# A change to a kernel

A Trainium2 kernel in raw Bass for eight cores. Each change is traced through the code before it is run; then its result is given, and at the end why.

## The inputs

From the reference program:

~~~python
kernel_name = 'mk_seq_postln_d1_jaxref_r8_d8bcbc'
_drawn_inputs = setup_inputs
def setup_inputs(seed: int=0):
    np.random.seed(seed)
    _w = jnp.asarray
    def _L0_attn_setup():
        import jax, jax.numpy as jnp
        import numpy as np
        NUM_HEADS = 16
        key = jax.random.key(seed)
        ks = jax.random.split(key, 5)
        B, S, D = (2, 256, 128)
        q = jax.random.normal(ks[0], (B, S, D), dtype=jnp.float32)
        k = jax.random.normal(ks[1], (B, S, D), dtype=jnp.float32)
        v = jax.random.normal(ks[2], (B, S, D), dtype=jnp.float32)
        in_w = jax.random.normal(ks[3], (3 * D, D), dtype=jnp.float32) * 0.02
        qkv_bias = jnp.zeros((3 * D,), dtype=jnp.float32)
        out_w = jax.random.normal(ks[4], (D, D), dtype=jnp.float32) * 0.02
        out_b = jnp.zeros((D,), dtype=jnp.float32)
        return {'q': q, 'k': k, 'v': v, 'in_w': in_w, 'qkv_bias': qkv_bias, 'out_w': out_w, 'out_b': out_b}
    _L0_attn_in = _L0_attn_setup()
    def _L0_ffn_setup():
        import jax, jax.numpy as jnp
        import numpy as np
        DIM = 128
        HIDDEN = 384
        SCALE = 1.0 / 127.0
        def _dequant(w_int, dtype):
            return w_int.astype(dtype) * jnp.asarray(SCALE, dtype)
        key = jax.random.key(seed)
        k_x, k_g, k_u, k_d = jax.random.split(key, 4)
        x = jax.random.normal(k_x, (4, 256, DIM), dtype=jnp.float32)
        w_gate = jax.random.randint(k_g, (HIDDEN, DIM), -127, 128, dtype=jnp.int32)
        w_up = jax.random.randint(k_u, (HIDDEN, DIM), -127, 128, dtype=jnp.int32)
        w_down = jax.random.randint(k_d, (DIM, HIDDEN), -127, 128, dtype=jnp.int32)
        return {'x': x, 'w_gate': w_gate, 'w_up': w_up, 'w_down': w_down}
    _L0_ffn_in = _L0_ffn_setup()
    _d = {'L0_attn_q': _L0_attn_in['q'], 'L0_attn_k': _L0_attn_in['k'], 'L0_attn_v': _L0_attn_in['v'], 'L0_attn_in_w': _L0_attn_in['in_w'], 'L0_attn_qkv_bias': _L0_attn_in['qkv_bias'], 'L0_attn_out_w': _L0_attn_in['out_w'], 'L0_attn_out_b': _L0_attn_in['out_b'], 'L0_ffn_w_gate': _L0_ffn_in['w_gate'], 'L0_ffn_w_up': _L0_ffn_in['w_up'], 'L0_ffn_w_down': _L0_ffn_in['w_down']}
    _x0 = _d['L0_attn_q']
    _d['L0_attn_q'] = jax.random.normal(jax.random.fold_in(jax.random.key(seed), 1), (8, 512, 128), dtype=_x0.dtype)
    del _x0
    return _d
def setup_inputs(seed=0):
    import zlib
    import numpy as np
    out = dict(_drawn_inputs(seed))
    spreads = {'L0_attn_qkv_bias': (0.0, 0.1), 'L0_attn_out_b': (0.0, 0.1)}
    factors = {'L0_attn_in_w': 8.0}
    for name, (base, spread) in spreads.items():
        noise = np.random.default_rng([zlib.crc32(name.encode()), seed]).standard_normal(out[name].shape)
        drawn = base * np.exp(spread * noise) if base else spread * noise
        out[name] = jnp.asarray(drawn.astype(out[name].dtype))
    for name, factor in factors.items():
        out[name] = (out[name] * factor).astype(out[name].dtype)
    return out
~~~

## The kernel

This version passes the check below. Parts that the changes do not touch are left out, as marked.

~~~python
from contextlib import ExitStack
import numpy as np
import concourse.bass as bass
from concourse import mybir
from concourse.bass_utils import run_bass_kernel_spmd
ALU = mybir.AluOpType
ACT = mybir.ActivationFunctionType
AX = mybir.AxisListType
F32 = mybir.dt.float32
BF16 = mybir.dt.bfloat16
I32 = mybir.dt.int32
NCORES = 8
P = 128
S = 512
D = 128
H = 16
HD = D // H
HID = 384
C = HID // P
J = 4
G = H // J
HALVES = 2
HALF = S // HALVES
NT = HALF // P
KT = S // P
UNITS = HALVES * G
TILES = NT * J
PAIRS = H // 2
SLOTS = 8
SHIFT_SLOTS = 2
WIDE_FROM = (UNITS - 2) * TILES
Q_PART, K_PART = (0, 0, 0, 1, 1, 2), (0, 1, 2, 0, 1, 0)
Q_SLOT, K_SLOT = (2, 5, 7), (2, 3, 4)
PARTS = 3
HEAD_ROWS = HD * SLOTS
SHIFT_ROWS = 2 * TILES
OROWS = 32
BANKS = 3
LEAD, GROWTH = 12, 5
DIRECT = (0,)
SPREAD_AT, FILL, WARM_STEPS = 9, 3, (1, 4)
SHIFT_AT, KEEP_SHIFT_AT, LAST_SHIFT_AT = 3, 1, 1
KEEP_AT, TURN_AT, FINISH_AT = 3, 6, 7
EPS = 1e-5
WEIGHT_SCALE = 1.0 / 127.0
SCORE_SCALE = 1.0 / float(HD) ** 0.5
TWO_ONES = float(np.uint32(0x3F803F80).view(np.float32))
WQ, WK, BIAS_Q, BIAS_K, ONES, FIRST = 0, P, 2 * P, 2 * P + 1, 2 * P + 2, 2 * P + 3
WV, WO, V_BIAS, IDENT, O_BIAS, LATER = 0, P, 2 * P, 3 * P, 4 * P, 4 * P + 1
def build_program():
    nc = bass.Bass("TRN2", target_bir_lowering=False)
    first_in = nc.dram_tensor("first_in", [P, FIRST], F32, kind="ExternalInput").ap()
    xT_in = nc.dram_tensor("xT_in", [P, S], F32, kind="ExternalInput").ap()
    later_in = nc.dram_tensor("later_in", [P, LATER], F32, kind="ExternalInput").ap()
    pick_in = nc.dram_tensor("pick_in", [P, 2, 2, PARTS, P], BF16, kind="ExternalInput").ap()
    ffn_in = nc.dram_tensor("ffn_in", [P, 3, HID], I32, kind="ExternalInput").ap()
    out = nc.dram_tensor("out", [S, D], F32, kind="ExternalOutput").ap()
    out_rows = out.rearrange("(h t p) d -> h p t d", h=HALVES, p=P)
    with ExitStack() as ctx:
        def sb(name, shape, dt=F32):
            return ctx.enter_context(nc.sbuf_tensor(name, shape, dt))
        def sem(name):
            return ctx.enter_context(nc.semaphore(name))
# ... lines 64 to 67 left out
        w_int = sb("w_int", [P, 3, HID], I32)
        w_ffn = sb("w_ffn", [P, 3, HID])
        eps = sb("eps", [P, NT])
        minus_half = sb("minus_half", [P, NT])
        q_rest, k_rest = sb("q_rest", [P, S]), sb("k_rest", [P, S])
        q_parts, k_parts = sb("q_parts", [P, SLOTS, S], BF16), sb("k_parts", [P, SLOTS, S], BF16)
# ... lines 74 to 76 left out
        primer = sb("primer", [P, 5])
        v_rows = sb("v_rows", [P, KT, P])
        v_ones = sb("v_ones", [P, G, KT, J, OROWS])
        neg_max = sb("neg_max", [P, 2, 2, TILES // 2])
        ident_bf = sb("ident_bf", [P, P], BF16)
# ... lines 82 to 85 left out
        o_raw = sb("o_raw", [P, 2, HALF])
        recip = sb("recip", [P, 2, NT, J])
        o_rows = sb("o_rows", [P, HALVES, NT, P])
        oT = sb("oT", [P, HALVES, HALF])
        xT_biased = sb("xT_biased", [P, S])
        x1, result = (sb(name, [P, HALVES, NT, P]) for name in ("x1", "result"))
        norm1, norm2 = ([sb(f"{name}{k}", [P, HALVES, NT, *width]) for name, width in
                         (("stats", (6,)), ("mean_var", (2,)), ("var_eps", ()), ("rstd", ()))] for k in (1, 2))
        x1T = sb("x1T", [P, HALVES, HALF])
        silu = sb("silu", [P, HALVES, C, HALF])
        hidden = sb("hidden", [P, HALVES, C, HALF])
        ps_a = ctx.enter_context(nc.psum_tensor("ps_a", [P, BANKS, S], F32))
        ps_b = ctx.enter_context(nc.psum_tensor("ps_b", [P, BANKS, S], F32))
        ps_o = ctx.enter_context(nc.psum_tensor("ps_o", [P, S], F32))
        ps_m = ctx.enter_context(nc.psum_tensor("ps_m", [P, S], F32))
# ... lines 101 to 115 left out
        k_filled = [sem(f"k_filled{p}") for p in range(PAIRS)]
        shift_filled = [sem(f"shift_filled{u}") for u in range(UNITS)]
        v_kept, v_filled = sem("v_kept"), sem("v_filled")
        w_scaled, x_bias_added = sem("w_scaled"), sem("x_bias_added")
        a_scored, a_reduced = sem("a_scored"), sem("a_reduced")
        max_split, shift_turned, shift_kept = sem("max_split"), sem("shift_turned"), sem("shift_kept")
        ident_made, spread_set = sem("ident_made"), sem("spread_set")
        b_scored, exp_done, pv_done = sem("b_scored"), sem("exp_done"), sem("pv_done")
        o_kept, o_turned, recip_made, o_rows_made = sem("o_kept"), sem("o_turned"), sem("recip_made"), sem("o_rows_made")
        rows_turned, rows_kept, out_made = sem("rows_turned"), sem("rows_kept"), sem("out_made")
        stats1, stats2, mv1, mv2 = sem("stats1"), sem("stats2"), sem("mv1"), sem("mv2")
        var1, var2, rstd1, rstd2 = sem("var1"), sem("var2"), sem("rstd1"), sem("rstd2")
        std1, std2 = sem("std1"), sem("std2")
        x1_made, x1T_made, x1T_kept = sem("x1_made"), sem("x1T_made"), sem("x1T_kept")
        gate_made, up_made, silu_done = sem("gate_made"), sem("up_made"), sem("silu_done")
        hidden_done, down_made = sem("hidden_done"), sem("down_made")
        result_made, stored = sem("result_made"), sem("stored")
        ident = later[:, IDENT:IDENT + P]
        y1 = ps_a[:, 0, 0:P], ps_a[:, 1, 0:P]
        y2 = (ps_a[:, 2, 0:P], ps_a[:, 2, P:2 * P]), y1
        gate_banks = ps_b[:, 0, :], ps_b[:, 1, :], ps_b[:, 2, :]
        up_banks = tuple(bank[:, HALF:2 * HALF] for bank in gate_banks), (ps_o[:, 0:HALF], ps_m[:, 0:HALF], ps_b[:, 0, HALF:2 * HALF])
        def b_bank(m):
            if m < WIDE_FROM or (m - WIDE_FROM) % (BANKS + 1) < BANKS:
                return ps_b[:, m % BANKS if m < WIDE_FROM else (m - WIDE_FROM) % (BANKS + 1), :]
            return ps_a[:, BANKS - 1, :]
        def b_bank_free(m):
            if m < WIDE_FROM + BANKS:
                return exp_done, m - BANKS + 1
            return (a_reduced, UNITS * TILES) if m == WIDE_FROM + BANKS else (exp_done, m - BANKS)
        def place(u):
            return divmod(u, G)
        def head(g, j):
            return (J * g + j) // 2, j % 2
        def scored_by(m):
            return min(UNITS * TILES, LEAD + m + min(m, GROWTH))
        block = ctx.enter_context(nc.Block())
        @block.sync
        def _(sp):
# ... lines 155 to 158 left out
            def fill_q(half, p):
                sp.dma_start(q_stack[:, half, p // 2, p % 2, :],
                             q_parts[2 * HD * p:2 * HD * (p + 1), :, HALF * half:HALF * (half + 1)]
                             ).then_inc(q_filled[half][p], 16)
            def fill_k(p):
                sp.dma_start(k_stack[:, p, :], k_parts[2 * HD * p:2 * HD * (p + 1), :, :]).then_inc(k_filled[p], 16)
            def fill_shift(u):
                half, g = place(u)
                sp.wait_ge(shift_kept, u)
                sp.dma_start(q_stack[0:P:HEAD_ROWS // 2, half, g, :, :].rearrange("c j s -> c (j s)"),
                             shift_parts[:, u % 2, :]).then_inc(shift_filled[u], 16)
# ... lines 170 to 193 left out
        def _(pe):
            pe.wait_ge(warm_set, 1)
            def keep_warm_in(bank, count):
                for _ in range(count):
                    pe.matmul(bank, warm[:, 0:P], warm[:, :], start=True, stop=True)
# ... lines 199 to 244 left out
            def score_b(m):
                u, b = divmod(m, TILES)
                (half, g), (kp, j) = place(u), divmod(b, J)
                p, hh = head(g, j)
                rows = slice(HEAD_ROWS * hh, HEAD_ROWS * (hh + 1))
                if b == 0:
                    pe.wait_ge(shift_filled[u], 2 if u in DIRECT else 16)
                if m >= BANKS:
                    pe.wait_ge(*b_bank_free(m))
                else:
                    pe.wait_ge(*((k_rested, 1), (k_rested, 2), (q_rested, 1))[m])
                for i in range(2):
# ... lines 257 to 259 left out
                last.then_inc(b_scored, 1)
            def weigh_values(u, kt):
                half, g = place(u)
                kp, i = divmod(kt, 2)
                if i == 0:
                    pe.wait_ge(exp_done, TILES * u + J * (kp + 1))
                if kt == 0:
                    pe.wait_ge(v_filled, g + 1)
                    if u == 0:
                        pe.wait_ge(q_rested, 2)
                    else:
                        pe.wait_ge(o_kept, u)
                for j in range(J):
                    last = pe.matmul(ps_o[OROWS * j:OROWS * (j + 1), 0:HALF], v_ones[:, g, kt, j, :],
                                     probs[:, u % 2, kp, j, HALF * i:HALF * (i + 1)], start=(kt == 0), stop=(kt == KT - 1))
                if i == 1:
                    last.then_inc(pv_done, 1)
            def turn_shift(u, free):
                pe.wait_ge(max_split, 2 * u + 2)
                pe.wait_ge(*free)
                if u in DIRECT:
                    for n in range(TILES // 2):
                        last = pe.matmul(ps_m[:, P * n:P * (n + 1)], max_spread[:, n, :], ident_bf[:, :],
                                         start=True, stop=True)
                else:
                    last = pe.matmul(ps_m[0:SHIFT_ROWS, 0:P], max_parts[:, u % 2, :, :, :]
                                     .rearrange("p h c n -> p (h c n)"), ident_bf[:, :], start=True, stop=True)
                last.then_inc(shift_turned, 1)
            def turn_outputs(u, free):
                pe.wait_ge(o_kept, u + 1)
                pe.wait_ge(*free)
                for t in range(NT):
                    last = pe.transpose(ps_m[:, t * P:(t + 1) * P], o_raw[:, u % 2, t * P:(t + 1) * P], ident)
                last.then_inc(o_turned, 1)
            def turn_rows(half, free):
                pe.wait_ge(o_rows_made, G * (half + 1))
                pe.wait_ge(*free)
                for t in range(NT):
                    last = pe.transpose(ps_m[:, t * P:(t + 1) * P], o_rows[:, half, t, :], ident)
                last.then_inc(rows_turned, 1)
            def residual_in(half, free):
                pe.wait_ge(x_bias_added, 1)
                pe.wait_ge(*free)
                for t in range(NT):
                    at = HALF * half + P * t
                    pe.matmul(y1[t], xT_biased[:, at:at + P], ident, start=True, stop=False)
            def project_out(half):
                pe.wait_ge(rows_kept, half + 1)
                for t in range(NT):
                    last = pe.matmul(y1[t], oT[:, half, t * P:(t + 1) * P], later[:, WO:WO + P], start=False, stop=True)
                last.then_inc(out_made, 1)
            def turn_x1(half, free):
                pe.wait_ge(x1_made, half + 1)
                pe.wait_ge(*free)
                for t in range(NT):
                    last = pe.transpose(ps_m[:, t * P:(t + 1) * P], x1[:, half, t, :], ident)
                last.then_inc(x1T_made, 1)
            def gate(half, c, free):
                pe.wait_ge(x1T_kept, half + 1)
                pe.wait_ge(w_scaled, 3)
                pe.wait_ge(*free)
                pe.matmul(gate_banks[c][:, 0:HALF], w_ffn[:, 0, c * P:(c + 1) * P], x1T[:, half, :],
                          start=True, stop=True).then_inc(gate_made, 1)
            def up(half, c, *free):
                for bank_free in free:
                    pe.wait_ge(*bank_free)
                pe.matmul(up_banks[half][c], w_ffn[:, 1, c * P:(c + 1) * P], x1T[:, half, :],
                          start=True, stop=True).then_inc(up_made, 1)
            def x1_in(half, t):
                pe.matmul(y2[half][t], ident, x1[:, half, t, :], start=True, stop=False)
            def down(half, c, t):
                pe.wait_ge(hidden_done, C * half + c + 1)
                last = pe.matmul(y2[half][t], hidden[:, half, c, t * P:(t + 1) * P],
                                 w_ffn[:, 2, c * P:(c + 1) * P], start=False, stop=(c == C - 1))
                if (c, t) == (C - 1, NT - 1):
                    last.then_inc(down_made, 1)
            for n in range(LEAD):
# ... lines 337 to 339 left out
                if n < LEAD - 1:
                    keep_warm_in(ps_b[:, BANKS - 1, :], 1 if n else 2)
                if n == SPREAD_AT:
                    pe.wait_ge(ident_made, 1)
                    turn_shift(0, (v_kept, 1))
            keep_warm_in(ps_b[:, BANKS - 1, :], FILL)
            pe.wait_ge(q_rested, 2)
            for m in range(UNITS * TILES):
                u, s = divmod(m, TILES)
                for n in range(scored_by(m), scored_by(m + 1)):
                    if WARM_STEPS[0] <= m < WARM_STEPS[1]:
                        keep_warm_in(ps_o[:, :], 1)
                    score_a(n)
                score_b(m)
                if s == 0 and u >= 1:
                    for kt in (0, 1):
                        weigh_values(u - 1, kt)
                if (u, s) == (G + 2, 1):
                    residual_in(0, (a_reduced, UNITS * TILES))
                if (u, s) == (G + 2, 2):
                    project_out(0)
                if (u, s) == (UNITS - 1, 1):
                    turn_x1(0, (o_rows_made, UNITS - 2))
                if s == (SHIFT_AT if u < G + 2 else LAST_SHIFT_AT) and u + 1 < UNITS:
                    turn_shift(u + 1, (shift_filled[0], 2) if u == 0 else (shift_kept, 1) if u == 1 else (o_rows_made, u - 1))
                if s == 3 and u >= 1:
                    for kt in (2, 3):
                        weigh_values(u - 1, kt)
                if (u, s) == (G + 1, 3):
                    turn_rows(0, (shift_kept, u + 1))
                if s == TURN_AT and 1 <= u < UNITS - 1:
                    turn_outputs(u - 1, (rows_kept, 1) if u == G + 1 else (shift_kept, u + 1))
            residual_in(1, (x1_made, 1))
            turn_outputs(UNITS - 2, (x1T_kept, 1))
            for kt in (0, 1):
                weigh_values(UNITS - 1, kt)
            gate(0, 0, (exp_done, UNITS * TILES - BANKS))
            for kt in (2, 3):
                weigh_values(UNITS - 1, kt)
            up(0, 0)
            gate(0, 1, (exp_done, UNITS * TILES - BANKS + 1))
            up(0, 1)
            turn_outputs(UNITS - 1, (o_rows_made, UNITS - 1))
            gate(0, 2, (exp_done, UNITS * TILES - BANKS + 2))
            up(0, 2)
            turn_rows(1, (o_rows_made, UNITS))
            pe.wait_ge(exp_done, UNITS * TILES)
            x1_in(0, 0)
            for c in range(C - 1):
                down(0, c, 0)
            project_out(1)
            down(0, C - 1, 0)
            x1_in(0, 1)
            for c in range(C):
                down(0, c, 1)
            turn_x1(1, (rows_kept, 2))
            for t in range(NT):
                x1_in(1, t)
            gate(1, 0, (hidden_done, 1))
            gate(1, 1, (hidden_done, 2))
            up(1, 0, (o_kept, UNITS))
            gate(1, 2, (hidden_done, C))
            up(1, 1, (x1T_kept, 2))
            for t in range(NT):
                down(1, 0, t)
            up(1, 2, (silu_done, C + 1))
            for c in range(1, C):
                for t in range(NT):
                    down(1, c, t)
        @block.scalar
        def _(act):
            act.dma_start(xT[:, :], xT_in).then_inc(xT_loaded, 16)
            act.wait_ge(warm_set, 1)
            act.activation(primer[:, 4:5], warm[:, 0:1], ACT.Exp)
            def first_part(made, n, dst, bank, bias, done):
                act.wait_ge(made, n + 1)
                act.activation(dst, bank[:, 0:HALF], ACT.Identity, bias=bias).then_inc(done, 1)
            def second_part(rested, n, dst, src, done):
                act.wait_ge(rested, n + 1)
                act.copy(dst, src).then_inc(done, 1)
            cols = [slice(HALF * n, HALF * (n + 1)) for n in range(2)]
            bias_q, bias_k = first[:, BIAS_Q:BIAS_Q + 1], first[:, BIAS_K:BIAS_K + 1]
            for n in range(2):
                first_part(k_made, n, k_parts[:, K_SLOT[0], cols[n]], ps_b[:, n, :], bias_k, k_first)
            first_part(q_made, 0, q_parts[:, Q_SLOT[0], cols[0]], ps_b[:, 2, :], bias_q, q_first)
            for n in range(2):
                second_part(k_rested, n, k_parts[:, K_SLOT[1], cols[n]], k_rest[:, cols[n]], k_second)
            second_part(q_rested, 0, q_parts[:, Q_SLOT[1], cols[0]], q_rest[:, cols[0]], q_second)
            first_part(q_made, 1, q_parts[:, Q_SLOT[0], cols[1]], ps_o, bias_q, q_first)
            act.wait_ge(k_picked, 1)
            act.activation(k_stack[:, 0, :], ps_a[:, 0, :], ACT.Identity, bias=first[:, ONES:ONES + 1]
                           ).then_inc(k_stacked[0], 1)
            act.wait_ge(q_picked, 1)
            act.copy(q_stack[:, 0, 0, :, :].rearrange("p j s -> p (j s)"), ps_a[:, 1, :]).then_inc(q_stacked, 1)
            act.wait_ge(v_made, 1)
            act.copy(v_rows[:, :, :].rearrange("p t n -> p (t n)"), ps_m[:, :]).then_inc(v_kept, 1)
            second_part(q_rested, 1, q_parts[:, Q_SLOT[1], cols[1]], q_rest[:, cols[1]], q_second)
            act.copy(q_parts[:, 3:5, cols[1]], q_parts[:, 2:3, cols[1]].to_broadcast([P, 2, HALF])
                     ).then_inc(q_late_repeated, 1)
            act.wait_ge(q_second, 2)
            act.copy(q_parts[:, 6, cols[1]], q_parts[:, 5, cols[1]]).then_inc(q_late_repeated, 1)
            act.wait_ge(ffn_loaded, 16)
            for w, scale in enumerate((WEIGHT_SCALE, WEIGHT_SCALE, WEIGHT_SCALE)):
                act.mul(w_ffn[:, w, :], w_int[:, w, :], scale).then_inc(w_scaled, 1)
            def exponential(m):
                u, b = divmod(m, TILES)
                kp, j = divmod(b, J)
                act.wait_ge(b_scored, m + 1)
                if u >= 2:
                    act.wait_ge(pv_done, 2 * (u - 2) + kp + 1)
                act.activation(probs[:, u % 2, kp, j, :], b_bank(m), ACT.Exp, scale=SCORE_SCALE
                               ).then_inc(exp_done, 1)
            def keep_shift_rows(u, hh):
                half, g = place(u)
                row = HEAD_ROWS * hh
                act.wait_ge(shift_turned, u + 1)
                act.copy(q_stack[row:row + SHIFT_SLOTS, half, g, :, :].rearrange("c j s -> c (j s)"),
                         ps_m[row:row + SHIFT_SLOTS, :]).then_inc(shift_filled[u], 1)
            def keep_shift(u):
                act.wait_ge(shift_turned, u + 1)
                if u >= 3:
                    act.wait_ge(shift_filled[u - 2], 16)
                act.copy(shift_parts[:, u % 2, :], ps_m[0:SHIFT_ROWS, 0:P]).then_inc(shift_kept, 1)
            def keep_outputs(u):
                act.wait_ge(pv_done, 2 * u + 2)
                if u >= 2:
                    act.wait_ge(o_turned, u - 1)
                act.copy(o_raw[:, u % 2, :], ps_o[:, 0:HALF]).then_inc(o_kept, 1)
            def keep_rows(half):
                act.wait_ge(rows_turned, half + 1)
                act.copy(oT[:, half, :], ps_m[:, 0:HALF]).then_inc(rows_kept, 1)
            def keep_x1T(half):
                act.wait_ge(x1T_made, half + 1)
                act.copy(x1T[:, half, :], ps_m[:, 0:HALF]).then_inc(x1T_kept, 1)
            def gate_silu(half, c):
                act.wait_ge(*((gate_made, C * half + c + 1) if half else (up_made, c + 1)))
                act.activation(silu[:, half, c, :], gate_banks[c][:, 0:HALF], ACT.Silu).then_inc(silu_done, 1)
            keep_shift_rows(0, 0)
            for m in range(UNITS * TILES):
                u, s = divmod(m, TILES)
                exponential(m)
                if s == KEEP_SHIFT_AT and u + 1 < UNITS:
                    keep_shift(u + 1)
                if s == KEEP_AT and u >= 1:
                    keep_outputs(u - 1)
                if (u, s) == (G + 1, 3):
                    keep_rows(0)
                if (u, s) == (UNITS - 1, 2):
                    keep_x1T(0)
            def deviation(norm, mv_done, done):
                _, mean_var, std, _ = norm
                act.wait_ge(mv_done, 2)
                act.activation(std[:, 1, :], mean_var[:, 1, :, 1], ACT.Sqrt, bias=eps[:, 0:1]).then_inc(done, 1)
            act.wait_ge(const_set, 2)
            act.activation(primer[:, 0:1], eps[:, 0:1], ACT.Silu)
            for c in range(C):
                gate_silu(0, c)
            act.activation(primer[:, 1:2], eps[:, 0:1], ACT.Sqrt)
            deviation(norm1, mv1, std1)
            act.activation(primer[:, 2:3], eps[:, 0:1], ACT.Silu)
            for c in range(C):
                gate_silu(1, c)
            act.activation(primer[:, 3:4], eps[:, 0:1], ACT.Sqrt)
            deviation(norm2, mv2, std2)
        @block.vector
        def _(dve):
            dve.memset(warm[:, :].bitcast(F32), 0.0).then_inc(warm_set, 1)
            for parts, word in ((q_parts, 0.0), (k_parts, TWO_ONES)):
                dve.memset(parts[:, 0:SHIFT_SLOTS, :].rearrange("p c s -> p (c s)").bitcast(F32), word
                           ).then_inc(slots_set, 1)
            cols = [slice(HALF * n, HALF * (n + 1)) for n in range(2)]
            bias_q, bias_k = first[:, BIAS_Q:BIAS_Q + 1], first[:, BIAS_K:BIAS_K + 1]
            def rest(part_made, n, rest_of, bank, bias, parts, done):
                dve.wait_ge(part_made, n + 1)
                dve.scalar_tensor_tensor(out=rest_of[:, cols[n]], in0=bank[:, 0:HALF], scalar=bias,
                                         in1=parts[:, 2, cols[n]], op0=ALU.add, op1=ALU.subtract).then_inc(done, 1)
            def third_part(rested, second_made, n, rest_of, second, third, done):
                dve.wait_ge(rested, n + 1)
                dve.wait_ge(second_made, n + 1)
                dve.tensor_tensor(third[:, cols[n]], rest_of[:, cols[n]], second[:, cols[n]], ALU.subtract
                                  ).then_inc(done, 1)
            def repeat(parts, to, part, columns, done):
                dve.tensor_copy(parts[:, to, columns], parts[:, part:part + 1, columns]
                                .to_broadcast(parts[:, to, columns].shape)).then_inc(done, 1)
            for n in range(2):
                rest(k_first, n, k_rest, ps_b[:, n, :], bias_k, k_parts, k_rested)
            rest(q_first, 0, q_rest, ps_b[:, 2, :], bias_q, q_parts, q_rested)
            for n in range(2):
                third_part(k_rested, k_second, n, k_rest, k_parts[:, K_SLOT[1], :], k_parts[:, K_SLOT[2], :], k_split)
            third_part(q_rested, q_second, 0, q_rest, q_parts[:, Q_SLOT[1], :], q_parts[:, Q_SLOT[2], :], q_split)
            repeat(k_parts, slice(5, 8, 2), 2, slice(0, S), k_repeated)
            repeat(k_parts, slice(6, 7), 3, slice(0, S), k_repeated)
            dve.wait_ge(k_picked, 1)
            dve.tensor_scalar(k_stack[:, 1, :], ps_a[:, 2, :], first[:, ONES:ONES + 1], None, ALU.add
                              ).then_inc(k_stacked[1], 1)
            repeat(q_parts, slice(3, 5), 2, cols[0], q_repeated)
            repeat(q_parts, slice(6, 7), 5, cols[0], q_repeated)
            def maxima(n):
                u, a = divmod(n, TILES)
                t, j = divmod(a, J)
                dve.wait_ge(a_scored, n + 1)
                at = NT * (j // 2) + t
                dve.tensor_reduce(neg_max[:, u % 2, j % 2, at:at + 1], ps_a[:, n % BANKS, :], AX.X, ALU.max,
                                  negate=True).then_inc(a_reduced, 1)
            def keep_shift_rows(u, hh):
                half, g = place(u)
                row = HEAD_ROWS * hh
                dve.wait_ge(shift_turned, u + 1)
                dve.tensor_copy(q_stack[row:row + SHIFT_SLOTS, half, g, :, :].rearrange("c j s -> c (j s)"),
                                ps_m[row:row + SHIFT_SLOTS, :]).then_inc(shift_filled[u], 1)
            def sums_inverse(u):
                dve.wait_ge(o_turned, u + 1)
                turned = ps_m[:, 0:HALF].rearrange("p (t j r) -> p t j r", t=NT, j=J)
                dve.reciprocal(recip[:, u % 2, :, :], turned[:, :, :, HD]).then_inc(recip_made, 1)
            def finish_heads(u):
                half, g = place(u)
                turned = ps_m[:, 0:HALF].rearrange("p (t j r) -> p t j r", t=NT, j=J)
                dve.wait_ge(recip_made, u + 1)
                dve.tensor_tensor(o_rows[:, half, :, J * HD * g:J * HD * (g + 1)]
                                  .rearrange("p t (j d) -> p t j d", j=J), turned[:, :, :, 0:HD],
                                  recip[:, u % 2, :, :].rearrange("p t (j o) -> p t j o", o=1)
                                  .to_broadcast([P, NT, J, HD]), ALU.mult).then_inc(o_rows_made, 1)
            def statistics(half, made, y, norm, stats_done, mv_done):
                stats, mean_var = norm[:2]
                dve.wait_ge(made, half + 1)
                for t in range(NT):
                    dve.bn_stats(stats[:, half, t, :], y[t]).then_inc(stats_done, 1)
                for t in range(NT):
                    dve.wait_ge(stats_done, NT * half + t + 1)
                    last = dve.bn_aggr(mean_var[:, half, t, :], stats[:, half, t, :])
                last.then_inc(mv_done, 1)
            def inverse(norm, var_ready, done):
                _, _, std, rstd = norm
                dve.wait_ge(var_ready, 1)
                dve.reciprocal(rstd[:, 1, :], std[:, 1, :]).then_inc(done, 1)
            def normalize(half, dst, y, norm, rstd_ready, done):
                _, mean_var, _, rstd = norm
                dve.wait_ge(rstd_ready, half + 1)
                for t in range(NT):
                    last = dve.tensor_scalar(dst[:, half, t, :], y[t], mean_var[:, half, t, 0:1],
                                             rstd[:, half, t:t + 1], ALU.subtract, ALU.mult)
                last.then_inc(done, 1)
            def keep_outputs(u):
                dve.wait_ge(pv_done, 2 * u + 2)
                dve.wait_ge(o_turned, u - 1)
                dve.tensor_copy(o_raw[:, u % 2, :], ps_o[:, 0:HALF]).then_inc(o_kept, 1)
            def keep_rows(half):
                dve.wait_ge(rows_turned, half + 1)
                dve.tensor_copy(oT[:, half, :], ps_m[:, 0:HALF]).then_inc(rows_kept, 1)
            def keep_x1T(half):
                dve.wait_ge(x1T_made, half + 1)
                dve.tensor_copy(x1T[:, half, :], ps_m[:, 0:HALF]).then_inc(x1T_kept, 1)
            def hidden_product(half, c):
                n = C * half + c
                dve.wait_ge(silu_done, n + 1)
                dve.wait_ge(up_made, n + 1)
                dve.tensor_tensor(hidden[:, half, c, :], silu[:, half, c, :], up_banks[half][c], ALU.mult
                                  ).then_inc(hidden_done, 1)
            def statistics_1(half):
                statistics(half, out_made, y1, norm1, stats1, mv1)
            def statistics_2(half):
                statistics(half, down_made, y2[half], norm2, stats2, mv2)
            for n in range(LEAD):
                maxima(n)
                if n == 0:
                    rest(q_first, 1, q_rest, ps_o, bias_q, q_parts, q_rested)
                if n == SPREAD_AT + 0:
                    keep_shift_rows(0, 1)
            for m in range(UNITS * TILES):
                u, s = divmod(m, TILES)
                for n in range(scored_by(m), scored_by(m + 1)):
                    maxima(n)
                if s == FINISH_AT and u >= 1:
                    sums_inverse(u - 1)
                    finish_heads(u - 1)
                if (u, s) == (G + 2, 0):
                    statistics_1(0)
                if (u, s) == (G + 2, 3):
                    normalize(0, x1, y1, norm1, rstd1, x1_made)
            keep_outputs(UNITS - 1)
            hidden_product(0, 0)
            sums_inverse(UNITS - 1)
            finish_heads(UNITS - 1)
            hidden_product(0, 1)
            keep_rows(1)
            hidden_product(0, 2)
            statistics_1(1)
            inverse(norm1, std1, rstd1)
            normalize(1, x1, y1, norm1, rstd1, x1_made)
            keep_x1T(1)
            statistics_2(0)
            for c in range(C):
                hidden_product(1, c)
            normalize(0, result, y2[0], norm2, rstd2, result_made)
            statistics_2(1)
            inverse(norm2, std2, rstd2)
            normalize(1, result, y2[1], norm2, rstd2, result_made)
        @block.gpsimd
        def _(pool):
            pool.memset(v_ones[:, :, :, :, :], 1.0).then_inc(ones_set, 1)
            pool.memset(minus_half[:, :], -0.5).then_inc(const_set, 1)
            pool.memset(eps[:, :], EPS).then_inc(const_set, 1)
# ... lines 642 to 650 left out
            for g in range(G):
                cols = slice(J * HD * g, J * HD * (g + 1))
                bias = later[:, V_BIAS:V_BIAS + P][:, cols].rearrange("p (o j d) -> p o j d", o=1, j=J)
                pool.tensor_tensor(v_ones[:, g, :, :, 0:HD], v_rows[:, :, cols].rearrange("p t (j d) -> p t j d", j=J),
                                   bias.to_broadcast([P, KT, J, HD]), ALU.add).then_inc(v_filled, 1)
            pool.wait_ge(xT_loaded, 16)
            pool.tensor_scalar(xT_biased[:, :], xT[:, :], later[:, O_BIAS:O_BIAS + 1], 1.0, ALU.add, ALU.mult
                               ).then_inc(x_bias_added, 1)
            def split_maxima(u):
                if u in DIRECT:
                    spread = max_spread[:, :, :].rearrange("p n (h r) -> p h n r", h=2)
                    high, low = spread[:, :, :, 0], spread[:, :, :, 1]
                else:
                    high, low = max_parts[:, u % 2, :, 0, :], max_parts[:, u % 2, :, 1, :]
                pool.wait_ge(a_reduced, TILES * (u + 1))
                if u >= 2:
                    pool.wait_ge(shift_turned, u - 1)
                pool.tensor_copy(high, neg_max[:, u % 2, :, :]).then_inc(max_split, 1)
                pool.wait_ge(max_split, 2 * u + 1)
                pool.tensor_tensor(low, neg_max[:, u % 2, :, :], high, ALU.subtract).then_inc(max_split, 1)
            def inverse_deviation(half, norm, mv_done, var_ready, ready):
                _, mean_var, var_eps, rstd = norm
                pool.wait_ge(mv_done, half + 1)
                pool.tensor_tensor(var_eps[:, half, :], mean_var[:, half, :, 1], eps[:, :], ALU.add
                                   ).then_inc(var_ready, 1)
                pool.wait_ge(var_ready, half + 1)
                pool.tensor_tensor(rstd[:, half, :], var_eps[:, half, :], minus_half[:, :], ALU.pow
                                   ).then_inc(ready, 1)
# ... lines 679 to 702 left out
        np.eye(P, dtype=np.float32), np.asarray(L0_attn_out_b)[:, None]], axis=1)
# ... lines 704 to 711 left out
~~~

## The check

Each version is built for the chip and then run in the instruction-level simulator with its race detector on. The run must end, and the outputs must be finite and agree with the reference within bounds. A version can fail by a data race, a semaphore race, a deadlock, NaN or inf, wrong values, a read of memory that it has not written, or a refusal by the build. The simulator fills memory that was never written with NaN and refuses most reads of bytes that still belong to an earlier tile.

## Change 1, to the kernel above

~~~diff
--- before.py
+++ after.py
@@ -39,7 +39,8 @@
 LEAD, GROWTH = 12, 5
 DIRECT = (0,)
 SPREAD_AT, FILL, WARM_STEPS = 9, 3, (1, 4)
-SHIFT_AT, KEEP_SHIFT_AT, LAST_SHIFT_AT = 3, 1, 1
+WARM_TAIL = 3, 2
+SHIFT_AT, KEEP_SHIFT_AT, LAST_SHIFT_AT = 2, 1, 1
 KEEP_AT, TURN_AT, FINISH_AT = 3, 6, 7
 EPS = 1e-5
 WEIGHT_SCALE = 1.0 / 127.0
@@ -126,15 +127,17 @@
         stats1, stats2, mv1, mv2 = sem("stats1"), sem("stats2"), sem("mv1"), sem("mv2")
         var1, var2, rstd1, rstd2 = sem("var1"), sem("var2"), sem("rstd1"), sem("rstd2")
         std1, std2 = sem("std1"), sem("std2")
+        last_kept = [sem(f"last_kept{t}") for t in range(NT)]
         x1_made, x1T_made, x1T_kept = sem("x1_made"), sem("x1T_made"), sem("x1T_kept")
         gate_made, up_made, silu_done = sem("gate_made"), sem("up_made"), sem("silu_done")
         hidden_done, down_made = sem("hidden_done"), sem("down_made")
         result_made, stored = sem("result_made"), sem("stored")
         ident = later[:, IDENT:IDENT + P]
         y1 = ps_a[:, 0, 0:P], ps_a[:, 1, 0:P]
-        y2 = (ps_a[:, 2, 0:P], ps_a[:, 2, P:2 * P]), y1
+        y2 = (ps_a[:, 2, 0:P], ps_o[:, 0:P]), y1
         gate_banks = ps_b[:, 0, :], ps_b[:, 1, :], ps_b[:, 2, :]
-        up_banks = tuple(bank[:, HALF:2 * HALF] for bank in gate_banks), (ps_o[:, 0:HALF], ps_m[:, 0:HALF], ps_b[:, 0, HALF:2 * HALF])
+        up_banks = (tuple(bank[:, HALF:2 * HALF] for bank in gate_banks),
+                    (ps_m[:, 0:HALF], ps_b[:, 0, HALF:2 * HALF], ps_b[:, 1, HALF:2 * HALF]))
         def b_bank(m):
             if m < WIDE_FROM or (m - WIDE_FROM) % (BANKS + 1) < BANKS:
                 return ps_b[:, m % BANKS if m < WIDE_FROM else (m - WIDE_FROM) % (BANKS + 1), :]
@@ -286,9 +289,12 @@
                                      .rearrange("p h c n -> p (h c n)"), ident_bf[:, :], start=True, stop=True)
                 last.then_inc(shift_turned, 1)
             def turn_outputs(u, free):
-                pe.wait_ge(o_kept, u + 1)
+                if u < UNITS - 1:
+                    pe.wait_ge(o_kept, u + 1)
                 pe.wait_ge(*free)
                 for t in range(NT):
+                    if u == UNITS - 1:
+                        pe.wait_ge(last_kept[t], 1)
                     last = pe.transpose(ps_m[:, t * P:(t + 1) * P], o_raw[:, u % 2, t * P:(t + 1) * P], ident)
                 last.then_inc(o_turned, 1)
             def turn_rows(half, free):
@@ -304,8 +310,8 @@
                     at = HALF * half + P * t
                     pe.matmul(y1[t], xT_biased[:, at:at + P], ident, start=True, stop=False)
             def project_out(half):
-                pe.wait_ge(rows_kept, half + 1)
-                for t in range(NT):
+                for t in range(NT):
+                    pe.wait_ge(rows_kept, NT * half + t + 1)
                     last = pe.matmul(y1[t], oT[:, half, t * P:(t + 1) * P], later[:, WO:WO + P], start=False, stop=True)
                 last.then_inc(out_made, 1)
             def turn_x1(half, free):
@@ -315,7 +321,7 @@
                     last = pe.transpose(ps_m[:, t * P:(t + 1) * P], x1[:, half, t, :], ident)
                 last.then_inc(x1T_made, 1)
             def gate(half, c, free):
-                pe.wait_ge(x1T_kept, half + 1)
+                pe.wait_ge(x1T_kept, NT * (half + 1))
                 pe.wait_ge(w_scaled, 3)
                 pe.wait_ge(*free)
                 pe.matmul(gate_banks[c][:, 0:HALF], w_ffn[:, 0, c * P:(c + 1) * P], x1T[:, half, :],
@@ -368,42 +374,40 @@
                 if (u, s) == (G + 1, 3):
                     turn_rows(0, (shift_kept, u + 1))
                 if s == TURN_AT and 1 <= u < UNITS - 1:
-                    turn_outputs(u - 1, (rows_kept, 1) if u == G + 1 else (shift_kept, u + 1))
+                    turn_outputs(u - 1, (rows_kept, NT) if u == G + 1 else (shift_kept, u + 1))
             residual_in(1, (x1_made, 1))
-            turn_outputs(UNITS - 2, (x1T_kept, 1))
-            for kt in (0, 1):
+            turn_outputs(UNITS - 2, (x1T_kept, NT))
+            for kt in range(KT):
                 weigh_values(UNITS - 1, kt)
             gate(0, 0, (exp_done, UNITS * TILES - BANKS))
-            for kt in (2, 3):
-                weigh_values(UNITS - 1, kt)
+            turn_outputs(UNITS - 1, (o_rows_made, UNITS - 1))
             up(0, 0)
             gate(0, 1, (exp_done, UNITS * TILES - BANKS + 1))
+            turn_rows(1, (o_rows_made, UNITS))
             up(0, 1)
-            turn_outputs(UNITS - 1, (o_rows_made, UNITS - 1))
             gate(0, 2, (exp_done, UNITS * TILES - BANKS + 2))
+            project_out(1)
             up(0, 2)
-            turn_rows(1, (o_rows_made, UNITS))
             pe.wait_ge(exp_done, UNITS * TILES)
-            x1_in(0, 0)
+            for t in range(NT):
+                x1_in(0, t)
             for c in range(C - 1):
-                down(0, c, 0)
-            project_out(1)
-            down(0, C - 1, 0)
-            x1_in(0, 1)
-            for c in range(C):
-                down(0, c, 1)
-            turn_x1(1, (rows_kept, 2))
+                for t in range(NT):
+                    down(0, c, t)
+            keep_warm_in(ps_m[:, :], WARM_TAIL[0])
+            turn_x1(1, (rows_kept, 2 * NT))
             for t in range(NT):
                 x1_in(1, t)
+            keep_warm_in(ps_b[:, 0, :], WARM_TAIL[1])
             gate(1, 0, (hidden_done, 1))
             gate(1, 1, (hidden_done, 2))
-            up(1, 0, (o_kept, UNITS))
+            up(1, 0)
             gate(1, 2, (hidden_done, C))
-            up(1, 1, (x1T_kept, 2))
+            up(1, 1, (silu_done, C + 1))
             for t in range(NT):
-                down(1, 0, t)
-            up(1, 2, (silu_done, C + 1))
-            for c in range(1, C):
+                down(0, C - 1, t)
+            up(1, 2, (silu_done, C + 2))
+            for c in range(C):
                 for t in range(NT):
                     down(1, c, t)
         @block.scalar
@@ -467,10 +471,16 @@
                 act.copy(o_raw[:, u % 2, :], ps_o[:, 0:HALF]).then_inc(o_kept, 1)
             def keep_rows(half):
                 act.wait_ge(rows_turned, half + 1)
-                act.copy(oT[:, half, :], ps_m[:, 0:HALF]).then_inc(rows_kept, 1)
-            def keep_x1T(half):
+                act.copy(oT[:, half, :], ps_m[:, 0:HALF]).then_inc(rows_kept, NT)
+            def keep_x1T(half, tiles):
                 act.wait_ge(x1T_made, half + 1)
-                act.copy(x1T[:, half, :], ps_m[:, 0:HALF]).then_inc(x1T_kept, 1)
+                cols = slice(tiles[0] * P, (tiles[-1] + 1) * P)
+                act.copy(x1T[:, half, cols], ps_m[:, cols]).then_inc(x1T_kept, len(tiles))
+            def keep_last(t):
+                act.wait_ge(pv_done, 2 * UNITS)
+                act.wait_ge(o_turned, UNITS - 2)
+                cols = slice(t * P, (t + 1) * P)
+                act.copy(o_raw[:, (UNITS - 1) % 2, cols], ps_o[:, cols]).then_inc(last_kept[t], 1)
             def gate_silu(half, c):
                 act.wait_ge(*((gate_made, C * half + c + 1) if half else (up_made, c + 1)))
                 act.activation(silu[:, half, c, :], gate_banks[c][:, 0:HALF], ACT.Silu).then_inc(silu_done, 1)
@@ -485,18 +495,21 @@
                 if (u, s) == (G + 1, 3):
                     keep_rows(0)
                 if (u, s) == (UNITS - 1, 2):
-                    keep_x1T(0)
+                    keep_x1T(0, (0, 1))
             def deviation(norm, mv_done, done):
                 _, mean_var, std, _ = norm
                 act.wait_ge(mv_done, 2)
                 act.activation(std[:, 1, :], mean_var[:, 1, :, 1], ACT.Sqrt, bias=eps[:, 0:1]).then_inc(done, 1)
+            keep_last(1)
             act.wait_ge(const_set, 2)
             act.activation(primer[:, 0:1], eps[:, 0:1], ACT.Silu)
-            for c in range(C):
-                gate_silu(0, c)
+            gate_silu(0, 0)
+            gate_silu(0, 1)
             act.activation(primer[:, 1:2], eps[:, 0:1], ACT.Sqrt)
             deviation(norm1, mv1, std1)
             act.activation(primer[:, 2:3], eps[:, 0:1], ACT.Silu)
+            keep_x1T(1, (1,))
+            gate_silu(0, 2)
             for c in range(C):
                 gate_silu(1, c)
             act.activation(primer[:, 3:4], eps[:, 0:1], ACT.Sqrt)
@@ -579,16 +592,19 @@
                     last = dve.tensor_scalar(dst[:, half, t, :], y[t], mean_var[:, half, t, 0:1],
                                              rstd[:, half, t:t + 1], ALU.subtract, ALU.mult)
                 last.then_inc(done, 1)
-            def keep_outputs(u):
-                dve.wait_ge(pv_done, 2 * u + 2)
-                dve.wait_ge(o_turned, u - 1)
-                dve.tensor_copy(o_raw[:, u % 2, :], ps_o[:, 0:HALF]).then_inc(o_kept, 1)
-            def keep_rows(half):
+            def keep_last(t):
+                dve.wait_ge(pv_done, 2 * UNITS)
+                dve.wait_ge(o_turned, UNITS - 2)
+                cols = slice(t * P, (t + 1) * P)
+                dve.tensor_copy(o_raw[:, (UNITS - 1) % 2, cols], ps_o[:, cols]).then_inc(last_kept[t], 1)
+            def keep_rows(half, t):
                 dve.wait_ge(rows_turned, half + 1)
-                dve.tensor_copy(oT[:, half, :], ps_m[:, 0:HALF]).then_inc(rows_kept, 1)
-            def keep_x1T(half):
+                cols = slice(t * P, (t + 1) * P)
+                dve.tensor_copy(oT[:, half, cols], ps_m[:, cols]).then_inc(rows_kept, 1)
+            def keep_x1T(half, t):
                 dve.wait_ge(x1T_made, half + 1)
-                dve.tensor_copy(x1T[:, half, :], ps_m[:, 0:HALF]).then_inc(x1T_kept, 1)
+                cols = slice(t * P, (t + 1) * P)
+                dve.tensor_copy(x1T[:, half, cols], ps_m[:, cols]).then_inc(x1T_kept, 1)
             def hidden_product(half, c):
                 n = C * half + c
                 dve.wait_ge(silu_done, n + 1)
@@ -616,20 +632,22 @@
                     statistics_1(0)
                 if (u, s) == (G + 2, 3):
                     normalize(0, x1, y1, norm1, rstd1, x1_made)
-            keep_outputs(UNITS - 1)
-            hidden_product(0, 0)
+            keep_last(0)
             sums_inverse(UNITS - 1)
             finish_heads(UNITS - 1)
+            hidden_product(0, 0)
+            for t in range(NT):
+                keep_rows(1, t)
             hidden_product(0, 1)
-            keep_rows(1)
-            hidden_product(0, 2)
             statistics_1(1)
             inverse(norm1, std1, rstd1)
             normalize(1, x1, y1, norm1, rstd1, x1_made)
-            keep_x1T(1)
+            keep_x1T(1, 0)
+            hidden_product(0, 2)
+            hidden_product(1, 0)
+            hidden_product(1, 1)
             statistics_2(0)
-            for c in range(C):
-                hidden_product(1, c)
+            hidden_product(1, 2)
             normalize(0, result, y2[0], norm2, rstd2, result_made)
             statistics_2(1)
             inverse(norm2, std2, rstd2)
~~~

### Trace

1. Hunks in order.
- Constants: `WARM_TAIL = 3, 2`; `SHIFT_AT` 3 to 2.
- Semaphores: two `last_kept`. `y2[0][1]` moves from `ps_a` bank 2 to `ps_o[:, 0:P]`; half-1 `up_banks` become `ps_m`, `ps_b` 0 high, `ps_b` 1 high.
- `turn_outputs`: unit 7 waits on `last_kept[t]`.
- `project_out`: waits `rows_kept` per tile. `gate`: waits `x1T_kept` at 2 or 4.
- PE tail: reordered, warm matmuls in `ps_m` and `ps_b` 0, changed frees.
- ACT: increments of `NT`; `keep_last(1)`; `keep_x1T(1, (1,))`; `gate_silu(0, 2)` moves later.
- DVE: `keep_last(0)`, `keep_rows` per tile, `keep_x1T(1, 0)`, hidden products reordered.

2. Sizes: HALF=256, NT=2, G=4, UNITS=8, TILES=8, C=3, KT=4, WIDE_FROM=48.

3. Does `SHIFT_AT = 2` ask for maxima not yet scored? At m=2, PE has scored up to `scored_by(3)` = 12+3+3 = 18, and `turn_shift(1)` needs 16. At m=8u+2 for later u, 8u+20 are scored against 8u+16 needed. ACT stands at `keep_shift(u + 1)` after exponential 8u+1, while `score_b(8u+2)` needs only `exp_done` 8u, so PE arrives. The `ps_m` guard for u=1 is `shift_kept` 1; for u=2 it is `o_rows_made` 1, made in unit 1 at s=7. For u=5, `o_rows_made` 4 is made in unit 4... `finish_heads(u-1)` at (4,7) is `finish_heads(3)`, the fourth. Unit 6 keeps its old position. `max_parts` stays guarded by `shift_turned` u-1. The move holds.

4. Do counts agree after increments of 2? ACT `keep_rows(0)` gives `rows_kept` 2. `project_out(0)` waits 1 then 2, both met by that one increment; `turn_outputs(4)` waits 2. DVE then gives 3 and 4, and `project_out(1)` waits 3 and 4; `rows_turned` 2 keeps those later. `x1T_kept`: ACT gives 2 for half 0; `gate(0, ...)` waits 2. DVE and ACT each add 1 for half 1, and the only wait there is 4, the full sum. No wait can be met by the wrong increment. The Trainium skill, overview page, names 1 as the step for compute semaphores; whether the builder would refuse 2 is not shown, and no order depends on it.

5. Tail, first part. PE: `turn_outputs(6)` needs `x1T_kept` 2 and `o_kept` 7, both from ACT in unit 7. `weigh_values(7, 0..3)` needs `exp_done` 60 and 64; `pv_done` reaches 16. `gate(0, 0)` reuses `ps_b` 0, whose last tile is 60, with `exp_done` 61. `turn_outputs(7)` needs `o_rows_made` 7 (DVE at (7,7), after `o_turned` 7) and both `last_kept`. DVE runs `keep_last(0)`, ACT runs `keep_last(1)`; neither depends on a later PE instruction. No cycle.

6. Tail, middle. `up(0, 0)` gives `up_made` 1, then `gate_silu(0, 0)`, then `hidden_product(0, 0)` after `finish_heads(7)`, which needs only `o_turned` 8. `turn_rows(1)` needs `o_rows_made` 8. Both `keep_rows` follow, `project_out(1)` completes, and `statistics_1(1)` leads through `mv1`, `std1` to `normalize(1)`. ACT has finished `gate_silu(0, 1)` before `deviation` and does not yet owe silu 3. `turn_x1(1)` needs `x1_made` 2, which `down(0, 0..1, t)` does not block, since these need `hidden_done` 1 and 2.

7. Tail, end. After `x1T_made` 2, ACT copies its tile and runs `gate_silu(0, 2)` with `up_made` 3; DVE makes hidden 3. `gate(1, 2)` takes 3. `up(1, 1)` waits silu 4, `down(0, 2, t)` waits hidden 3, `up(1, 2)` waits silu 5. DVE then has hidden 4, hidden 5, `statistics_2(0)` on `down_made` 1 (issued before `up(1, 2)`), and hidden 6. The order closes without a cycle.

8. Do the new PSUM writes overwrite live data? `x1_in(0, 1)` starts in `ps_o`; both readers ended, since PE waited on both `last_kept`. Its start clears only bank `ps_o`, and nothing else starts there before `down(0, 2, 1)`, so the partial sum survives. `ps_a` 2 is free after `exp_done` 64. Warm matmuls in `ps_m` follow `rows_kept` 4, waited for in `project_out(1)`. Those in `ps_b` 0 follow `hidden_done` 1, waited for in `down(0, 0, t)`, and hidden 1 implies silu 1. `up(1, 0)` in `ps_m` follows `x1T_kept` 4, taken by `gate(1, 0)`. `up(1, 1)` beside the gate half of `ps_b` 0 follows silu 4, `up(1, 2)` beside that of `ps_b` 1 follows silu 5. `x1_in(1, t)` follows `x1_made` 2. All closed.

9. Are `o_raw` and `x1T` complete before use? `o_raw[:, 1]` is rewritten after `o_turned` 6, i.e. after `turn_outputs(5)`. Each transposed tile waits for its own copy. `x1T` waits for 4. The SBUF halves written by the two engines are disjoint.

10. What separates the two engines inside a bank? `keep_last(0)` on DVE reads `ps_o[:, 0:128]` and `keep_last(1)` on ACT reads `ps_o[:, 128:256]`, on all 128 partitions. `ps_o` is one 2 KiB bank. DVE waits `pv_done` 16 and `o_turned` 6; ACT waits the same two values. Neither waits on the other's `last_kept`. ACT's preceding exponential 63 is already implied by `pv_done` 16, so ACT can start as soon as that arrives. DVE can be delayed by `finish_heads(6)`, but no wait imposes an order.

11. The same pattern recurs in `ps_m`: after `x1T_made` 2, DVE `keep_x1T(1, 0)` reads columns 0:128 and ACT `keep_x1T(1, (1,))` reads 128:256. DVE has just finished `normalize`, ACT has finished its primer; both are held on the same semaphore and can leave together. Nothing orders them.

12. Does a read against a read count? The PSUM page of the Trainium skill says that ScalarE and VectorE on one bank and quadrant at once raise PSUM_COLLISION, disjoint columns and read pairs included, with wrong data for the readers. The earlier paired read, `keep_shift_rows(0, 0)` and `(0, 1)`, used rows 0 and 64, different quadrants. Here all four quadrants are shared. The check counts a PSUM bank conflict as a data race; whether its detector includes two reads is the remaining doubt.

13. Weighing: no cycle, stale buffer or miscounted wait appears. What stands is the unordered ACT and DVE access to one bank, first in `ps_o`, then in `ps_m`. The forecast is a bank conflict reported as a data race, with a pass as the alternative if only pairs with a write are examined.

Verdict before the run: it fails with a data race (chance of passing: 42 in 100).

### Result

The version failed with a data race.

~~~text
PsumBankConflict: PSUM bank conflict (core 0): DVE READ(ps_o) and the earlier Activation READ(ps_o) both use PSUM bank 6, partitions 0-31, and nothing orders them: the earlier instruction is Activation instruction #100 and engine DVE is only synchronized with Activation instructions through #99.
Prior Instruction I-1086 : ACT TensorCopy out=[dt.float32@o_raw_set+384:[[512, 128], [1, 128]]] in=[dt.float32@ps_o_set+128:[[512, 128], [1, 128]]]  update:S[last_kept1]++1
Current Instruction I-1308 : DVE TensorCopy out=[dt.float32@o_raw_set+256:[[512, 128], [1, 128]]] in=[dt.float32@ps_o_set:[[512, 128], [1, 128]]]  update:S[last_kept0]++1
~~~

## Trying a fix

Step 10 found this fault: `I-1308` is DVE `keep_last(0)`, `I-1086` is ACT `keep_last(1)`, Activation #100; DVE is synchronized only through #99, and bank 6 is `ps_o`. DVE must wait for `last_kept[1]`. Step 11's `ps_m` pair gets the opposite wait, ACT on `x1T_kept` 3.

~~~diff
--- before.py
+++ after.py
@@ -476,4 +476,6 @@
                 act.wait_ge(x1T_made, half + 1)
                 cols = slice(tiles[0] * P, (tiles[-1] + 1) * P)
+                if tiles[0] > 0:
+                    act.wait_ge(x1T_kept, NT * half + tiles[0])
                 act.copy(x1T[:, half, cols], ps_m[:, cols]).then_inc(x1T_kept, len(tiles))
             def keep_last(t):
@@ -597,4 +599,5 @@
                 dve.wait_ge(o_turned, UNITS - 2)
                 cols = slice(t * P, (t + 1) * P)
+                dve.wait_ge(last_kept[NT - 1], 1)
                 dve.tensor_copy(o_raw[:, (UNITS - 1) % 2, cols], ps_o[:, cols]).then_inc(last_kept[t], 1)
             def keep_rows(half, t):
~~~

ACT `keep_last(1)` waits on nothing DVE's `keep_last(0)` makes, so the first wait closes no cycle. `x1T_kept` stands at 2 before `x1T_made` 2; DVE adds the third and ACT the fourth, so waiting for 3 names DVE's copy exactly. Both shared banks then have ordered readers. The other gate, up, warm and residual banks are guarded on recount. A hidden semaphore fault or one in the left-out lines remains the risk, a small one. Chance of passing: 88 in 100.

The patched version passed the check.

The pass confirms that the ordered copies satisfy the detector and that the extra waits close no cycle; the patched version was not run on a chip. The patch cures the fault and keeps both splits, but gives up the overlap of each pair of copies. "DVE must wait for `last_kept[1]`" is too strong: ACT waiting for `last_kept[0]`, or one engine making both copies, also orders them. The `ps_m` wait was not tested alone.

## Why change 1 failed

The deciding rule is that two engines on one PSUM bank and quadrant have to be ordered, even for two reads at disjoint columns. The Trainium skill (PSUM) states it, and the detector enforces it. Before the change one DVE copy, `keep_outputs(UNITS - 1)`, read all of unit 7's output, and one DVE copy, `keep_x1T(1)`, read both tiles.

A chip could be harmed too: the page reports PSUM_COLLISION, with mostly wrong data for colliding readers, when such reads overlap. Whether these copies overlap on a chip was not run.

The trace in hindsight. The forecast was right, and by the true cause. Step 10 decided it, and step 12 supplied the rule. Step 6 shortens a chain in "needs only `o_turned` 8": `finish_heads(7)` itself waits for `recip_made` 8, which `sums_inverse(7)` gives on the same engine after its wait for `o_turned` 8. The order found there still holds.

The first result settles step 12's doubt, since the detector does count two reads. Step 11's second pair in `ps_m` is real by the code, but no run reported it: the first run stopped at `ps_o`, and the patched version orders both pairs. Its pass also settles step 4's doubt, since the build takes the increments of 2. Step 3's scoring counts rest partly on the left-out body of `score_a`.

To carry over. When a copy out of one PSUM bank is split by columns between ScalarE and VectorE, check that a wait orders the two parts. Disjoint columns and read-only access do not make sharing a bank and quadrant safe.
